# A change to a kernel

A Trainium2 kernel in raw Bass. Each change is traced through the code before it is run; then its result is given, and at the end why.

## The inputs

From the reference program:

~~~python
kernel_name = 'mk_seq_postln_d1_jaxref_r8_d94f27'
~~~

The reference program's inputs, by name, type and shape:

~~~text
L0_attn_hidden_states: float32 [1, 1024, 512]
L0_attn_in_proj_w: float32 [18560, 512]
L0_attn_conv_w: float32 [10240, 1, 4]
L0_attn_conv_b: float32 [10240]
L0_attn_dt_bias: float32 [128]
L0_attn_A_log: float32 [128]
L0_attn_D: float32 [128]
L0_attn_norm_w: float32 [8192]
L0_attn_out_proj_w: float32 [512, 8192]
L0_ffn_weight: float32 [512, 512]
L0_ffn_bias: float32 [512]
~~~

## The kernel

This version passes the check below. Parts that the changes do not touch are left out, as marked.

~~~python
from contextlib import ExitStack
import concourse.bass as bass
import concourse.mybir as mybir
import numpy as np
F32 = mybir.dt.float32
I32 = mybir.dt.int32
BF16 = mybir.dt.bfloat16
ALU = mybir.AluOpType
ACT = mybir.ActivationFunctionType
AX_X = mybir.AxisListType.X
P = 128
L, HID, NH, HD, G, NS, KC = 1024, 512, 128, 64, 8, 128, 4
DIN = NH * HD
NCH = L // P
KH = HID // P
UPG = DIN // G // P
HPG = NH // G
UNITS = G * UPG
HALF = L // 2
EPS = 1e-5
PAD = KC - 1
SPLITS = 3
SELK = SPLITS * HPG
def bank_items(v, first, last):
    items = []
    if not (last and v == UPG - 1):
        items.append("x")
    if v >= 5 or (v == 0 and not first):
        items.append("a")
    elif v and not first:
        items.append("o")
    items.append("z")
    if v in (2, 4) and not last:
        items.append("bc")
    if v == 0 and not first:
        items.append("var")
    if v == UPG - 1 and not last:
        items += ["cb", "bn"]
    return items
PROLOGUE_ITEMS = ["b", "c", "x", "cb", "bn"]
ITEMS_PER_GROUP = sum(len(bank_items(v, False, False)) for v in range(UPG))
BANK_BASE = (len(PROLOGUE_ITEMS) + sum(len(bank_items(v, True, False)) for v in range(UPG))
             - ITEMS_PER_GROUP)
EPILOGUE_ITEMS = ["a", "var"] + ["o"] * 4
def bank_count(g, v, item, first, last, nth=0):
    base = len(PROLOGUE_ITEMS) if first else ITEMS_PER_GROUP * g + BANK_BASE
    before = sum(len(bank_items(u, first, last)) for u in range(v))
    if v == UPG:
        return base + before + EPILOGUE_ITEMS.index(item) + nth + 1
    return base + before + bank_items(v, first, last).index(item) + 1
class Event:
    def __init__(self, sem, per=1, start=0):
        self.sem, self.per, self.start = sem, per, start
    def at(self, n, i=None):
        i = self.per if i is None else i + 1
        return self.per * (n - self.start) + i
def build(nc, a):
    with ExitStack() as ctx:
        def sb(name, shape, dt=F32):
            return ctx.enter_context(nc.sbuf_tensor(name, shape, dt))
        def psum(name, cols):
            return ctx.enter_context(nc.psum_tensor(name, [P, cols], F32))
        def sem(name):
            return ctx.enter_context(nc.semaphore(name))
# ... lines 65 to 67 left out
        acc = sb("acc", [P, NCH, HID])
        accg = sb("accg", [P, NCH, HID])
        raw = sb("raw", [P, 2 * HID])
        rawo = sb("rawo", [P, HID])
        ws = sb("ws", [P, 2, 2, 2, HID], BF16)
        wo = sb("wo", [P, 2, UPG, HID], BF16)
        ys = sb("ys", [P, 2, UPG, L], BF16)
        bcraw = sb("bcraw", [P, HID])
# ... lines 76 to 104 left out
        ones = sb("ones", [P, 1])
# ... lines 106 to 112 left out
        bank_full = [sem("bank0_full"), sem("bank1_full")]
        bank_free = [sem("bank0_free"), sem("bank1_free")]
        raw_in, rawo_in, par_in = sem("raw_in"), sem("rawo_in"), sem("par_in")
        bcraw_in, bcpar_in = sem("bcraw_in"), sem("bcpar_in")
        csg_in, hp_in, hpc_in = sem("csg_in"), sem("hp_in"), sem("hpc_in")
        w_hi = sem("w_hi")
        wsplit = event("wsplit", 1, -1)
# ... lines 120 to 135 left out
        states = event("states")
# ... lines 137 to 161 left out
        w_sets, wo_w, pars, bc_w, bc_pars = a["w_sets"], a["wo_w"], a["pars"], a["bc_w"], a["bc_pars"]
# ... lines 163 to 168 left out
        fw = ws[:].rearrange("p a b c n -> p (a b c n)").bitcast(F32).rearrange("p (o n) -> p o n", o=4)
        fbias = bcraw[:]
        fwx = xT[:].rearrange("p a t -> p (a t)").rearrange("p (o n) -> p o n", o=4)
        fres = [zT[:, 0:HID], zT[:, HID:]]
# ... lines 173 to 185 left out
        def fwt(s, k):
            part = ys[:, s // 2, 0:4].rearrange("p u t -> p (u t)")
            at = (s % 2) * 4 * HID + k * HID
            return part[:, at:at + HID]
        def fqt_bank(c):
            return pb[:, (c % 2) * 512:(c % 2) * 512 + 256].bitcast(BF16)
        def f_bank(c):
            return (pd[:, 0:HID], pd[:, HID:], pa[0][:], pa[1][:])[c % 4]
        stage = accg[:].rearrange("p c n -> p (c n)")
        T = [acc[:].rearrange("p c n -> p (c n)")[:, i * L:(i + 1) * L] for i in range(4)]
# ... lines 196 to 203 left out
        def over_chunks(t):
            return t.unsqueeze(1).broadcast_to([P, NCH, P])
# ... lines 206 to 215 left out
                for v in range(UPG):
                    step(g, v)
            for v in range(UPG):
                step(G - 1, v, last=True)
            after()
        block = ctx.enter_context(nc.Block())
        @block.sync
        def _(sp):
            def before():
                for i in range(2):
                    sp.dma_start(stage.rearrange("p (k t) -> p k t", k=KH)[:, 2 * i:2 * i + 2],
                                 a["hT"].rearrange("(k p) t -> p k t",
                                                   p=P)[:, 2 * i:2 * i + 2]).then_inc(hs_in[i], 16)
                    if i == 0:
                        sp.dma_start(raw[:, 0:HID], a["dt_w"]).then_inc(dtw_in, 16)
                for dst, src in ((dtb, a["dt_bias"].unsqueeze(0).broadcast_to([P, NH])),
                                 (alog, a["A_log"].unsqueeze(0).broadcast_to([P, NH])),
                                 (tri[:], a["tri"]), (e127, a["e127"]), (identf[:], a["identf"]),
                                 (identb[:], a["identb"]), (sel[:], a["sel"])):
                    sp.dma_start(dst, src).then_inc(cin, 16)
                load_bc(0, 0)
            def load_bc(g, i):
                if not (isinstance(g, int) and g == 0 and i == 0):
                    sp.wait_ge(bcw_split, 2 * g + i)
                sp.dma_start(bcraw[:], bc_w[2 * g + i]).then_inc(bcraw_in, 16)
                if i == 0:
                    if not (isinstance(g, int) and g == 0):
                        sp.wait_ge(bc_conv, 6 * g)
                    sp.dma_start(bcpar[:], bc_pars[g]).then_inc(bcpar_in, 16)
            def load_group(g):
                n = UPG * g - 1
                sp.wait_ge(pc_full.sem, pc_full.at(n))
                sp.dma_start(csg[:], cs_dram[g]).then_inc(csg_in, 16)
                sp.wait_ge(gl_lo.sem, gl_lo.at(n))
                sp.dma_start(hp[:, 0:3], hp_dram[g, :, 0:3]).then_inc(hp_in, 16)
                sp.wait_ge(scan.sem, scan.at(n))
                sp.dma_start(hp[:, 3], hp_dram[g, :, 3]).then_inc(hpc_in, 16)
            def step(g, v, prologue=False, first=False, last=False):
# ... lines 254 to 260 stand in the diff
                        if k < 2:
                            sp.dma_start(par[:, k], pars[k]).then_inc(par_in, 16)
                        if k == 1:
                            load_bc(0, 1)
                    sp.wait_ge(s_dve, SETUP_DVE_HP)
                    sp.wait_ge(s_act, SETUP_ACT)
                    for i in range(SPLITS):
                        sp.dma_start(csg[i * HPG:(i + 1) * HPG, :],
                                     csp[0:HPG, i, :]).then_inc(csg_in, 16)
                    sp.dma_start(hp[:, 0:3], hpx[:, 0, 0:3]).then_inc(hp_in, 16)
                    sp.dma_start(hp[:, 3], hpx[:, 0, 3]).then_inc(hpc_in, 16)
                    sp.dma_start(hp_dram.rearrange("g p k c h -> p g (k c h)"),
                                 hpx.rearrange("p g k c h -> p g (k c h)")).then_inc(s_hp, 16)
                    for i in range(SPLITS):
                        sp.dma_start(cs_dram[:, i * HPG:(i + 1) * HPG, :],
                                     csp[:, i, :]).then_inc(s_hp, 16)
                    return
                if v == 0 and not first:
                    load_group(g)
                if first and v == UPG - 1:
# ... lines 281 to 295 stand in the diff
                sp.dma_start(hid, a["hidden"].rearrange("(c p) n -> p c n", p=P)).then_inc(hid_in, 16)
                sp.dma_start(fbias,
                             a["ffn_bias"].unsqueeze(0).broadcast_to([P, HID])).then_inc(fbias_in, 16)
                for c in range(NCH):
                    sp.wait_ge(fo_ready, c + 1)
                    sp.dma_start(a["out"][c * P:(c + 1) * P, :], acc[:, c]).then_inc(f_out, 16)
                sp.wait_ge(f_out, 16 * NCH)
            walk(sp, step, before, after)
        @block.tensor
        def _(pe):
            def three(out, lhi, llo, rhi, rlo, start, stop):
                pe.matmul(out, lhi, rhi, start=start, stop=False)
                pe.matmul(out, lhi, rlo, start=False, stop=False)
                return pe.matmul(out, llo, rhi, start=False, stop=stop)
            def project(out, whi, wlo, half):
                for k in range(KH):
                    c, t = slice(k * P, (k + 1) * P), slice(half * HALF, (half + 1) * HALF)
                    last = three(out, whi[:, c], wlo[:, c], hs[:, 0, k, t], hs[:, 1, k, t],
                                 k == 0, k == KH - 1)
                return last
            def bank(b, count):
                if not (isinstance(count, int) and count == 1):
                    pe.wait_ge(bank_free[b], count - 1)
                return pa[b][:]
            def before():
                pe.wait_ge(s_pool, 3)
                pe.wait_ge(s_act, SETUP_ACT_W)
                pe.wait_ge(s_dve, 3)
                for c in range(NCH):
                    for k in range(KH):
                        t, h = slice(c * P, (c + 1) * P), slice(k * P, (k + 1) * P)
                        last = three(pb[:, t], hs[:, 0, k, t], hs[:, 1, k, t],
                                     ws[:, 0, 0, 0, h], ws[:, 0, 1, 0, h], k == 0, k == KH - 1)
                last.then_inc(s_pe, 1)
                for i, item in enumerate("bc"):
                    pe.wait_ge(bcw_split, i + 1)
                    for b in range(2):
                        project(bank(b, i + 1), bcw[:, 0], bcw[:, 1], b).then_inc(bank_full[b], 1)
                pe.wait_ge(wsplit.sem, wsplit.at(-1))
                for b in range(2):
                    project(bank(b, 3), ws[:, 1, 0, 0], ws[:, 1, 1, 0], b).then_inc(bank_full[b], 1)
                pe.wait_ge(s_dve, SETUP_DVE_ADT)
                for i in range(2):
                    last = pe.matmul(pc[i][:], tri[:], T[1][:, i * 512:(i + 1) * 512],
# ... lines 340 to 342 left out
                for c in range(NCH):
                    pe.transpose(pb[:, c * P:(c + 1) * P], T[2][:, c * P:(c + 1) * P], identf[:])
                for i in range(2):
                    last = pe.matmul(pd[:, i * 512:(i + 1) * 512], e127,
                                     T[2][:, i * 512:(i + 1) * 512], start=True, stop=True)
                last.then_inc(s_pe, 1)
            def cb_items(g, count_cb, count_bn):
                pe.wait_ge(bc_lo, 2 * g + 2)
                pe.wait_ge(bc_hi, 2 * g + 2)
                for b in range(2):
# ... lines 353 to 357 left out
                    last.then_inc(bank_full[b], 1)
                for b in range(2):
# ... lines 360 to 363 left out
                    last.then_inc(bank_full[b], 1)
            def step(g, v, prologue=False, first=False, last=False):
# ... lines 366 to 371 left out
                w = ws[:, v % 2]
                def broadcast(i):
# ... lines 374 to 381 left out
                    if i < 4:
                        which = sel[:, h, 0:1].broadcast_to([SELK, P])
# ... lines 384 to 401 left out
                def out_tile(b):
# ... lines 403 to 406 left out
                    if v in range(1, 5):
                        out_half(bank(b, count("o")), 2 * (v - 1) + b, 4).then_inc(bank_full[b], 1)
                    else:
                        out_half(bank(b, count("a")), 2 * ((v - 5) % UPG) + b,
                                 0).then_inc(bank_full[b], 1)
                def project_z(b):
                    project(bank(b, count("z")), w[:, 0, 1], w[:, 1, 1], b).then_inc(bank_full[b], 1)
# ... lines 414 to 417 left out
                pe.wait_ge(wsplit.sem, wsplit.at(n))
                for b in range(2):
                    if not (last and v == UPG - 1):
                        project(bank(b, count("x")), w[:, 0, 0], w[:, 1, 0], b).then_inc(bank_full[b], 1)
# ... lines 422 to 447 left out
                m.then_inc(states.sem, 1)
# ... lines 449 to 452 left out
                if v in (2, 4) and not last:
                    i = (2, 4).index(v)
                    pe.wait_ge(bcw_split, 2 * (g + 1) + i + 1)
                    for b in range(2):
                        project(bank(b, count("bc")), bcw[:, 0], bcw[:, 1], b).then_inc(bank_full[b], 1)
# ... lines 458 to 461 left out
            def out_half(out, tile, u0):
                t = slice(tile * P, (tile + 1) * P)
                for u in range(u0, u0 + 4):
                    m = three(out, ys[:, 0, u, t], ys[:, 1, u, t], wo[:, 0, u], wo[:, 1, u],
# ... lines 466 to 477 left out
            def variance(g, count):
                n = UPG * g
                pe.wait_ge(y_ssq.sem, y_ssq.at(n - 1))
                for b in range(2):
                    out = bank(b, count)
                    for c in range(4):
                        m = pe.matmul(out[:, c:c + 1], ssq[:, (4 * b + c) * P:(4 * b + c + 1) * P],
                                      ones[:], start=True, stop=True)
                    m.then_inc(bank_full[b], 1)
            def after():
                n = UNITS
# ... lines 489 to 491 left out
                for b in range(2):
                    out_half(bank(b, count("a")), NCH - 2 + b, 0).then_inc(bank_full[b], 1)
# ... lines 494 to 497 left out
                for tile in range(NCH):
                    b = tile % 2
                    out_half(bank(b, count("o", tile // 2)), tile, 4).then_inc(bank_full[b], 1)
# ... lines 501 to 522 left out
                        pe.wait_ge(acc_end, NCH)
                    if c >= 4:
                        pe.wait_ge(f_sum, c - 3)
                    for k in range(KH):
                        for s in range(SPLITS):
                            m = pe.matmul(f_bank(c), fqts[:, c % 4, k * P:(k + 1) * P], fwt(s, k),
                                          start=(k == 0 and s == 0), stop=(k == KH - 1 and s == 2))
                    m.then_inc(f_mm, 1)
                for c in range(NCH):
                    transpose_tokens(c)
                    if c:
                        linear(c - 1)
                linear(NCH - 1)
            walk(pe, step, before, after)
        @block.scalar
        def _(act):
            A = act.activation
            def before():
                for i in range(2):
                    act.wait_ge(hs_in[i], 16)
                    A(hs[:, 0, 2 * i:2 * i + 2].rearrange("p k t -> p (k t)"),
                      stage[:, 2 * i * L:(2 * i + 2) * L], ACT.Copy).then_inc(s_act, 1)
                act.wait_ge(dtw_in, 16)
                A(ws[:, 0, 0, 0], raw[:, 0:HID], ACT.Copy).then_inc(s_act, 1)
                bcw_take(0, 0)
                act.wait_ge(s_dve, SETUP_DVE_X)
                A(T[1], T[0], ACT.Abs).then_inc(s_act, 1)
                act.wait_ge(s_act, SETUP_ACT_ABS)
                A(T[1], T[1], ACT.Exp, scale=-1.0).then_inc(s_act, 1)
                act.wait_ge(cin, 16 * 7)
                A(alog, alog, ACT.Exp).then_inc(s_act, 1)
                act.wait_ge(s_pool, 2)
                set_hi(0, 1)
                act.wait_ge(bank_full[1], 1)
                bcw_take(0, 1)
                set_hi(1, 0)
                bc_take(0, 0, 1, None, True)
                bc_finish(0, 0, True)
                bc_take(0, 1, 2, None, False)
# ... lines 562 to 567 stand in the diff
                A(csp[:, 0], pb[:], ACT.Copy).then_inc(s_act, 1)
                A(by_group(3), chunk_group_head(pd[:]), ACT.Exp).then_inc(s_act, 1)
                act.wait_ge(s_dve, SETUP_DVE_DIFF)
                A(T[3], T[3], ACT.Exp).then_inc(s_act, 1)
                act.wait_ge(s_dve, SETUP_DVE_R1)
                A(csp[:, 1], res1, ACT.Copy).then_inc(s_act, 1)
                act.wait_ge(s_dve, SETUP_DVE_R2)
                A(csp[:, 2], res2, ACT.Copy).then_inc(s_act, 1)
            def set_hi(k, parity):
                act.wait_ge(raw_in, 16 * (k + 1))
                A(ws[:, parity, 0], raw[:].rearrange("p (a n) -> p a n", a=2),
                  ACT.Copy).then_inc(w_hi, 1)
            def bcw_take(g, i):
                act.wait_ge(bcraw_in, 16 * (2 * g + i + 1))
                A(bcw[:, 0], bcraw[:], ACT.Copy).then_inc(bcw_hi, 1)
            def bc_conv_in(b, i, count, g):
                act.wait_ge(bank_full[b], count)
                A(xpad[:, PAD + b * HALF:PAD + (b + 1) * HALF], pa[b][:], ACT.Copy)
                A(bcT[:, b * HALF:(b + 1) * HALF], pa[b][:], ACT.Identity,
                  bias=bcpar[:, i, KC:KC + 1], scale=bcpar[:, i, KC - 1:KC]).then_inc(bank_free[b], 1)
            def bc_take(g, i, count, n, first):
                if n is not None:
                    act.wait_ge(conv.sem, conv.at(n))
                act.wait_ge(bcpar_in, 16 * (g + 1))
                if not (first and i == 0):
                    act.wait_ge(bc_lo, 2 * g + i)
                for b in range(2):
                    bc_conv_in(b, i, count, g)
            def bc_finish(g, i, prologue=False):
                act.wait_ge(bc_conv, 3 * (2 * g + i + 1))
                A(bcT[:], bcT[:], ACT.Silu).then_inc(bc_silu, 1)
                act.wait_ge(bc_silu, 2 * g + i + 1)
                A((bT, cnext)[i][:, 0], bcT[:], ACT.Copy).then_inc(bc_hi, 1)
            def x_take(k, vk, count, b):
                if b == 0:
                    act.wait_ge(par_in, 16 * (k + 1))
                act.wait_ge(bank_full[b], count)
                A(xpad[:, PAD + b * HALF:PAD + (b + 1) * HALF], pa[b][:], ACT.Copy)
                A(xT[:, vk % 2, b * HALF:(b + 1) * HALF], pa[b][:], ACT.Identity,
                  bias=par[:, vk % 4, KC:KC + 1],
                  scale=par[:, vk % 4, KC - 1:KC]).then_inc(bank_free[b], 1)
            def wo_high(m, vm):
                act.wait_ge(rawo_in, 16 * (m + 1))
                A(wo[:, 0, vm], rawo[:], ACT.Identity, scale=par[:, vm % 4, 6:7]).then_inc(wo_hi.sem, 1)
            def keep_half(b, tile, count):
                act.wait_ge(bank_full[b], count)
                A(accg[:, tile], pa[b][:], ACT.Copy).then_inc(bank_free[b], 1)
            def bn_take(count):
                for b in range(2):
                    act.wait_ge(bank_full[b], count)
# ... lines 618 to 623 left out
            def spread(g, count):
                for b in range(2):
                    act.wait_ge(bank_full[b], count)
                    A(sd[:, 4 * b:4 * b + 4], pa[b][:, 0:4], ACT.Sqrt, bias=eps[:],
                      scale=1.0 / (DIN // G)).then_inc(bank_free[b], 1)
            def step(g, v, prologue=False, first=False, last=False):
# ... lines 630 to 649 left out
                    act.wait_ge(glm.sem, glm.at(n, i))
                    if not (first and v == 0):
                        act.wait_ge(ydiag.sem, ydiag.at(n - 1, i))
                    A(gl[:, i, 0], ex[:, i % 2], ACT.Copy).then_inc(gl_hi.sem, 1)
                x_next = not (last and v == UPG - 1)
                keep = v >= 5 or (v == 0 and not first)
                keep_tile = 2 * ((v - 5) % UPG)
                if v == 0:
                    act.wait_ge(hp_in, 16 * (g + 1))
                decay(0)
                if x_next:
                    act.wait_ge(conv.sem, conv.at(n - 1))
                    if v in (3, 5) and not last:
                        act.wait_ge(bc_conv, 3 * (2 * (g + 1) + (3, 5).index(v) + 1))
                    if not (first and v == 0):
                        act.wait_ge(y_diag.sem, y_diag.at(n - 1))
                    x_take(n + 1, v + 1, count("x"), 0)
                decay(1)
                matrix_hi(0)
                matrix_hi(1)
                if x_next:
                    x_take(n + 1, v + 1, count("x"), 1)
                if v in (2, 4) and not last:
                    act.wait_ge(ct_ready, g + 1)
                    bcw_take(g + 1, (2, 4).index(v))
                decay(2)
                decay(3)
                if keep:
                    keep_half(0, keep_tile, count("a"))
                if first and v == 1:
                    act.wait_ge(s_hp, 16 * (1 + SPLITS))
                if not (first and v == 0):
                    gate_parts(n - 1, (v - 1) % UPG)
                if keep:
                    keep_half(1, keep_tile + 1, count("a"))
                matrix_hi(2)
                matrix_hi(3)
                for b in range(2):
# ... lines 688 to 693 stand in the diff
                    act.wait_ge(conv.sem, conv.at(n))
                    A(xT[:, (v + 1) % 2], xT[:, (v + 1) % 2], ACT.Silu).then_inc(x_ready.sem, 1)
                if not (first and v == 0):
                    act.wait_ge(y_ssq.sem, y_ssq.at(n - 1))
                for b in range(2):
                    act.wait_ge(pc_full.sem, pc_full.at(n, 4 + b))
                    A(eb[:, b * HALF:(b + 1) * HALF], pc[b][:], ACT.Exp).then_inc(ebd.sem, 1)
                act.wait_ge(scan.sem, scan.at(n))
                if not (first and v == 0):
                    act.wait_ge(yoff.sem, yoff.at(n - 1))
                A(sts[:, 0, 1:].rearrange("p c n -> p (c n)"),
                  st[:, 1:].rearrange("p c n -> p (c n)"), ACT.Copy).then_inc(st_hi.sem, 1)
                if v in (2, 4) and not last:
                    bc_take(g + 1, (2, 4).index(v), count("bc"), n, False)
                if v == 0 and not first:
                    spread(g, count("var"))
                if v == UPG - 1 and not last:
                    bn_take(count("bn"))
            def after():
                n = UNITS
                def count(item, nth=0):
                    return bank_count(G - 1, UPG, item, False, True, nth)
                for b in range(2):
                    keep_half(b, NCH - 2 + b, count("a"))
                gate_parts(n - 1, UPG - 1)
                spread(G, count("var"))
                def roots(i, h, stat, done):
                    act.wait_ge(stat, 4 * (h + 1))
                    A(half(root[i], h), means(i, h)[:, :, 1], ACT.Sqrt, bias=eps[:]).then_inc(done, 1)
                def normed(i, h, out, ready, done):
                    act.wait_ge(ready, h + 1)
                    for c in range(4 * h, 4 * h + 4):
                        A(out[:, c], acc[:, c], ACT.Identity, bias=column(nmr[i], c),
                          scale=column(rs[i], c)).then_inc(done, 1)
                def scaled(h):
                    act.wait_ge(fx_scale, h + 1)
                    for c in range(4 * h, 4 * h + 4):
                        A(hid[:, c], accg[:, c], ACT.Copy, scale=column(finv, c)).then_inc(fx_scaled, 1)
                def part(s, k):
                    src, ready, done = ((pc[k % 2][:], fw_tr, fw_p0), (fres[k % 2], fw_r1, fw_p1),
                                        (fres[k % 2], fw_r2, fw_p2))[s]
                    act.wait_ge(ready, k + 1)
                    A(fwt(s, k), src, ACT.Copy).then_inc(done, 1)
# ... lines 737 to 756 left out
        def _(dve):
# ... lines 758 to 762 left out
            def before():
# ... lines 764 to 772 left out
                chain(dve.tensor_tensor(ws[:, 0, 1, 0], raw[:, 0:HID], ws[:, 0, 0, 0], ALU.subtract))
                dve.wait_ge(s_pe, 1)
                dve.wait_ge(cin, 16 * 7)
                chain(dve.tensor_tensor(chunks(T[0]), chunks(pb[:]), over_chunks(dtb), ALU.add))
                assert made[0] == SETUP_DVE_X
                dve.wait_ge(s_act, SETUP_ACT_A)
                chain(dve.tensor_scalar(T[2], T[1], 2.0, None, ALU.add))
                chain(dve.reciprocal(T[2], T[2]))
                chain(dve.tensor_tensor(T[2], T[2], T[1], ALU.mult))
                chain(dve.tensor_tensor(T[3], T[2], T[2], ALU.mult))
                chain(dve.tensor_scalar(T[1], T[3], 1.0 / 19, None, ALU.mult))
                for d in (17, 15, 13, 11, 9, 7, 5, 3):
                    if d == 11:
                        bc_conv_of(0, 0, 1)
                    chain(dve.scalar_tensor_tensor(T[1], T[1], 1.0 / d, T[3], ALU.add, ALU.mult))
                chain(dve.scalar_tensor_tensor(T[1], T[1], 1.0, T[2], ALU.add, ALU.mult))
                chain(dve.tensor_scalar(T[0], T[0], 0.0, None, ALU.max))
                chain(dve.scalar_tensor_tensor(T[0], T[1], 2.0, T[0], ALU.mult, ALU.add))
                chain(dve.scalar_tensor_tensor(chunks(T[1]), chunks(T[0]), -1.0, over_chunks(alog),
                                               ALU.mult, ALU.mult))
# ... lines 793 to 795 left out
                chain(dve.tensor_copy(T[2][:, 0:512], pc[0][:]))
                chain(dve.tensor_copy(T[2][:, 512:], pc[1][:]))
# ... lines 798 to 801 left out
                chain(dve.tensor_tensor(T[3], pd[:], T[2], ALU.subtract))
# ... lines 803 to 808 left out
                chain(dve.tensor_copy(by_group(0), chunk_group_head(T[0])))
                chain(dve.tensor_tensor(by_group(1), chunk_group_head(T[0]), chunk_group_head(T[3]),
                                        ALU.mult))
                chain(dve.tensor_copy(by_group(2), chunk_group_head(T[2])))
                assert made[0] == SETUP_DVE_HP
            def conv_taps(dst, taps, ev_sem, base, between=()):
                for j in range(PAD):
                    i = PAD - 1 - j
                    dve.scalar_tensor_tensor(dst, xpad[:, i:i + L], taps[:, i:i + 1], dst, ALU.mult,
# ... lines 818 to 831 left out
            def cb_take(g, count):
                for b in range(2):
                    dve.wait_ge(bank_full[b], count)
                    m = dve.tensor_tensor(cbm[:, 4 * b:4 * b + 4],
                                          pa[b][:].rearrange("p (c n) -> p c n", c=4),
                                          tri[:].unsqueeze(1).broadcast_to([P, 4, P]), ALU.mult)
# ... lines 838 to 843 left out
            def gate_diag(m, vm):
# ... lines 845 to 848 left out
                dve.scalar_tensor_tensor(yt[:], xT[:, vm % 2], par[:, vm % 4, 5:6], pd[:], ALU.mult,
                                         ALU.add).then_inc(y_diag.sem, 1)
            def wo_low(m, vm):
                dve.wait_ge(wo_hi.sem, wo_hi.at(m))
                dve.scalar_tensor_tensor(wo[:, 1, vm], rawo[:], par[:, vm % 4, 6:7],
                                         wo[:, 0, vm], ALU.mult, ALU.subtract).then_inc(wo_lo.sem, 1)
            def decay_off(m):
                dve.wait_ge(yoff.sem, yoff.at(m))
                dve.wait_ge(ebd.sem, ebd.at(m))
                dve.tensor_tensor(eb[:, P:], pb[:, P:], eb[:, P:], ALU.mult).then_inc(y_off.sem, 1)
# ... lines 859 to 862 left out
            def gate(m, z_count):
# ... lines 864 to 866 left out
                dve.tensor_tensor(yt[:], yt[:], zT[:], ALU.mult).then_inc(y_gate.sem, 1)
            def join_halves(tile, b, count):
                dve.wait_ge(bank_full[b], count)
                dve.tensor_tensor(accg[:, tile], accg[:, tile], pa[b][:], ALU.add).then_inc(bank_free[b], 1)
            def add_out(tile, b, count):
                join_halves(tile, b, count)
                dve.wait_ge(bank_free[b], count)
                dve.scalar_tensor_tensor(acc[:, tile], accg[:, tile], rstd[:, tile:tile + 1],
                                         acc[:, tile], ALU.mult, ALU.add).then_inc(acc_end, 1)
# ... lines 876 to 880 left out
            def step(g, v, prologue=False, first=False, last=False):
# ... lines 882 to 891 left out
                def times(kind, dst, ev, used):
                    if started:
                        dve.wait_ge(used.sem, used.at(n - 1))
                    dve.tensor_tensor(dst[:].rearrange("p (c h d) -> p c h d", c=NCH, h=2),
                                      pb[:].rearrange("p (c h d) -> p c h d", c=NCH, h=2),
                                      hp[:, kind, :, 2 * v:2 * v + 2].unsqueeze(3)
                                      .broadcast_to([P, NCH, 2, HD]), ALU.mult).then_inc(ev.sem, 1)
                def times_hi(part, src, ready, hi, used):
# ... lines 900 to 902 left out
                    dve.tensor_copy(part[:, 0].rearrange("p c n -> p (c n)"), src[:]).then_inc(hi.sem, 1)
                def matrix(i):
                    dve.wait_ge(expd.sem, expd.at(n, i))
                    dve.tensor_tensor(ex[:, i % 2], ex[:, i % 2],
                                      cbm[:, 4 * (i % 2):4 * (i % 2) + 4].rearrange("p c n -> p (c n)"),
                                      ALU.mult).then_inc(glm.sem, 1)
# ... lines 909 to 914 left out
                if v == 0:
                    for b in range(2):
                        dve.wait_ge(bank_free[b], len(PROLOGUE_ITEMS) - 1 if first else
# ... lines 918 to 936 left out
                times_hi(xd, xdf, xd_f, xd_hi, states)
# ... lines 938 to 945 left out
                def scan_start():
                    if v == 0:
                        dve.wait_ge(hpc_in, 16 * (g + 1))
                    dve.wait_ge(states.sem, states.at(n))
# ... lines 950 to 952 left out
                def scan_next(c):
                    dve.wait_ge(scan.sem, scan.at(n, c - 1))
                    for h in range(2):
                        r = slice(h * HD, (h + 1) * HD)
                        m = dve.scalar_tensor_tensor(
                            st[:, c + 1, r], st[:, c, r], hp[:, 3, c, 2 * v + h:2 * v + h + 1],
                            pb[:, c * P + h * HD:c * P + (h + 1) * HD], ALU.mult, ALU.add)
# ... lines 960 to 975 left out
            def after():
                n = UNITS
# ... lines 978 to 985 left out
                E, N = xdf[:, 0:HID], xdf[:, HID:]
                def to_grid(out, src, done):
                    magic = 1.5 * 2.0 ** 22
                    link(dve.tensor_scalar(E.bitcast(I32), src.bitcast(I32), 0x7F800000, None,
                                           ALU.bitwise_and))
                    link(dve.tensor_scalar(E, E, 1.0, None, ALU.max))
                    link(dve.scalar_tensor_tensor(N, E, -2.0 ** -23, src, ALU.mult, ALU.add))
                    link(dve.scalar_tensor_tensor(N, E, magic, N, ALU.mult, ALU.add))
                    dve.scalar_tensor_tensor(out, E, magic, N, ALU.mult, ALU.subtract).then_inc(done, 1)
                def scales(amax, top, scale, inv, neg):
                    link(dve.tensor_scalar(scale, amax, top, 1.0 / 6.0, ALU.min, ALU.mult))
                    link(dve.tensor_scalar(neg, scale, -1.0, None, ALU.mult))
# ... lines 998 to 1006 left out
                def norm_scales(i, h, rooted, done):
                    dve.wait_ge(rooted, h + 1)
                    link(dve.reciprocal(half(rs[i], h), half(root[i], h)))
                    dve.scalar_tensor_tensor(half(nmr[i], h), means(i, h)[:, :, 0], -1.0,
                                             half(rs[i], h), ALU.mult, ALU.mult).then_inc(done, 1)
# ... lines 1012 to 1033 left out
                def token_sum(c):
                    dve.wait_ge(f_mm, c + 1)
                    dve.wait_ge(fx_bias, c + 1)
                    dve.scalar_tensor_tensor(acc[:, c], f_bank(c), column(fneg, c), accg[:, c],
                                             ALU.mult, ALU.add).then_inc(f_sum, 1)
# ... lines 1039 to 1043 left out
                scales(wmax, 3.0e38, wscale, winv, wneg).then_inc(fw_scale, 1)
                rstd_take(G, bank_count(G - 1, UPG, "var", False, True))
                for tile in range(NCH):
                    add_out(tile, tile % 2, bank_count(G - 1, UPG, "o", False, True, tile // 2))
                    if tile < 4:
                        dve.wait_ge(fw_scaled, tile + 1)
                        if tile:
                            dve.wait_ge(fw_grid, tile)
                        to_grid(fwx[:, tile], fwx[:, tile], fw_grid)
                    if tile:
                        stat1(tile - 1)
                    if tile == 4:
                        norm_scales(0, 0, n1_root, n1_ready)
                    if tile == 6:
                        token_scales(0)
                stat1(NCH - 1)
                norm_scales(0, 1, n1_root, n1_ready)
                token_grid(0)
                token_grid(1)
                token_scales(1)
                rest1(0)
                rest1(1)
                token_grid(2)
                rest1(2)
                rest1(3)
                token_grid(3)
                for c in range(4):
                    token_grid(4 + c)
                    token_sum(c)
                token_sum(4)
                token_sum(5)
                norm_scales(1, 0, n2_root, n2_ready)
                token_sum(6)
                token_sum(7)
                norm_scales(1, 1, n2_root, n2_ready)
            walk(dve, step, before, after)
        @block.gpsimd
        def _(pool):
            def before():
# ... lines 1083 to 1094 stand in the diff
            def split_bc(g, i):
                pool.wait_ge(bcw_hi, 2 * g + i + 1)
                pool.tensor_tensor(bcw[:, 1], bcraw[:], bcw[:, 0], ALU.subtract).then_inc(bcw_split, 1)
            def bc_low(g, i):
                pool.wait_ge(bc_hi, 2 * g + i + 1)
                pool.tensor_tensor((bT, cnext)[i][:, 1], bcT[:], (bT, cnext)[i][:, 0],
                                   ALU.subtract).then_inc(bc_lo, 1)
            def add_out(g, tile, b, count):
                if tile == 0:
                    pool.wait_ge(rstd_ready, g)
                pool.wait_ge(bank_free[b], count)
                pool.tensor_tensor(accg[:, tile], accg[:, tile],
                                   rstd[:, tile:tile + 1].broadcast_to([P, HID]),
                                   ALU.mult).then_inc(acc_scaled, 1)
                pool.wait_ge(acc_scaled, NCH * (g - 1) + tile + 1)
                pool.tensor_tensor(acc[:, tile], acc[:, tile], accg[:, tile],
                                   ALU.add).then_inc(acc_sum, 1)
            def add_off(m):
                pool.wait_ge(y_off.sem, y_off.at(m))
                pool.wait_ge(y_diag.sem, y_diag.at(m))
                pool.tensor_tensor(yt[:, P:], yt[:, P:], eb[:, P:], ALU.add).then_inc(y_sum.sem, 1)
            def gate_low(m, vm):
                pool.wait_ge(y_hi.sem, y_hi.at(m))
                pool.tensor_tensor(ys[:, 1, vm], yt[:], ys[:, 0, vm], ALU.subtract).then_inc(y_lo.sem, 1)
            def gate_sum(m, vm):
                pool.wait_ge(y_sq.sem, y_sq.at(m))
                if vm == 0:
                    pool.tensor_tensor(ssq[:], eb[:], ones[:].broadcast_to([P, L]),
                                       ALU.mult).then_inc(y_ssq.sem, 1)
                else:
                    pool.wait_ge(y_ssq.sem, y_ssq.at(m - 1))
                    pool.tensor_tensor(ssq[:], ssq[:], eb[:], ALU.add).then_inc(y_ssq.sem, 1)
            def step(g, v, prologue=False, first=False, last=False):
# ... lines 1128 to 1148 stand in the diff
                    pool.wait_ge(hi.sem, hi.at(n))
                    pool.tensor_tensor(part[:, 1].rearrange("p c n -> p (c n)"), f[:],
                                       part[:, 0].rearrange("p c n -> p (c n)"),
                                       ALU.subtract).then_inc(lo.sem, 1)
                    if f is xdf and not (first and v == 0):
                        gate_low(n - 1, (v - 1) % UPG)
                if not (first and v == 0):
                    gate_sum(n - 1, (v - 1) % UPG)
                if v in (3, 5) and not last:
                    bc_low(g + 1, (3, 5).index(v))
# ... lines 1159 to 1164 stand in the diff
                gate_sum(UNITS - 1, UPG - 1)
                def by_scale(out, w, column, done):
                    pool.tensor_tensor(out.rearrange("p (q i) -> p q i", i=P),
                                       w.rearrange("p (q i) -> p q i", i=P),
                                       column.unsqueeze(2).broadcast_to([P, 4, P]),
                                       ALU.mult).then_inc(done, 1)
                pool.wait_ge(fw_scale, 1)
                for o in range(4):
                    by_scale(fwx[:, o], fw[:, o], winv[:, 4 * o:4 * o + 4], fw_scaled)
                pool.wait_ge(hid_in, 16)
                for c in range(NCH):
                    pool.wait_ge(acc_end, c + 1)
                    pool.tensor_tensor(acc[:, c], acc[:, c], hid[:, c], ALU.add).then_inc(res_sum, 1)
                    if c < 4:
                        pool.wait_ge(fw_grid, c + 1)
                        by_scale(fw[:, c], fwx[:, c], wneg[:, 4 * c:4 * c + 4], fw_quant)
                pool.wait_ge(fbias_in, 16)
                for k in range(KH):
                    pool.wait_ge(fw_p1, k + 1)
                    pool.tensor_tensor(fres[k % 2], fres[k % 2], fwt(1, k),
                                       ALU.subtract).then_inc(fw_r2, 1)
                    for c in (2 * k, 2 * k + 1):
                        pool.wait_ge(fx_scaled, c + 1)
                        pool.tensor_tensor(accg[:, c], accg[:, c], fbias, ALU.add).then_inc(fx_bias, 1)
            walk(pool, step, before, after)
def kernel(L0_attn_hidden_states, L0_attn_in_proj_w, L0_attn_conv_w, L0_attn_conv_b, L0_attn_dt_bias,
           L0_attn_A_log, L0_attn_D, L0_attn_norm_w, L0_attn_out_proj_w, L0_ffn_weight, L0_ffn_bias):
    import concourse.bacc as bacc
    from concourse.bass_utils import run_bass_kernel_spmd
    import ml_dtypes
    f32 = np.float32
    hidden = np.asarray(L0_attn_hidden_states)[0]
    w = np.asarray(L0_attn_in_proj_w)
# ... lines 1198 to 1204 stand in the diff
    taps = np.concatenate([np.asarray(L0_attn_conv_w)[:, 0, :],
                           np.asarray(L0_attn_conv_b)[:, None]], axis=1).reshape(-1, P, KC + 1)
    pars = np.zeros((UNITS, P, 8), f32)
    pars[:, :, 0:KC + 1] = taps[:UNITS]
    pars[:, :, 5] = np.repeat(np.asarray(L0_attn_D), HD).reshape(UNITS, P)
    pars[:, :, 6] = np.asarray(L0_attn_norm_w).reshape(UNITS, P)
    bc_pars = np.stack([taps[UNITS:UNITS + G], taps[UNITS + G:]], axis=2)
    e127 = np.zeros((P, P), f32)
    e127[P - 1] = 1.0
# ... lines 1214 to 1220 stand in the diff
        "identf": np.eye(P, dtype=f32), "identb": np.eye(P).astype(ml_dtypes.bfloat16),
        "tri": np.triu(np.ones((P, P), f32)), "e127": e127, "sel": sel,
    }
    ins = {k: np.ascontiguousarray(x) for k, x in ins.items()}
    nc = bacc.Bacc("TRN2", target_bir_lowering=False, num_devices=1)
    aps = {k: nc.dram_tensor("in_" + k, x.shape, mybir.dt.from_np(x.dtype), kind="ExternalInput").ap()
           for k, x in ins.items()}
    aps["out"] = nc.dram_tensor("out", (L, HID), F32, kind="ExternalOutput").ap()
    aps["hp_dram"] = nc.dram_tensor("hp_dram", (G, P, 4, NCH, HPG), F32, kind="Internal").ap()
    aps["cs_dram"] = nc.dram_tensor("cs_dram", (G, SELK, L), BF16, kind="Internal").ap()
    build(nc, aps)
    r = run_bass_kernel_spmd(nc, [{"in_" + k: x for k, x in ins.items()}], core_ids=[0])
    return r.results[0]["out"].reshape(1, L, HID)
~~~

## The check

Each version is built for the chip and then run in the instruction-level simulator with its race detector on. The run must end, and the outputs must be finite and agree with the reference within bounds. A version can fail by a data race, a semaphore race, a deadlock, NaN or inf, wrong values, a read of memory that it has not written, or a refusal by the build. The simulator fills memory that was never written with NaN and refuses most reads of bytes that still belong to an earlier tile.

## Change 1, to the kernel above

~~~diff
--- before.py
+++ after.py
@@ -254,7 +254,7 @@
                 n = UPG * g + v
                 if prologue:
                     sp.wait_ge(s_dve, 3)
-                    for k in range(3):
+                    for k in range(4):
                         if k:
                             sp.wait_ge(wsplit.sem, k)
                         sp.dma_start(raw[:], w_sets[k]).then_inc(raw_in, 16)
@@ -281,15 +281,15 @@
                     sp.wait_ge(s_hp, 16 * (1 + SPLITS))
                 if v in (0, 3) and not last:
                     load_bc(g + 1, (0, 3).index(v))
-                if not (last and v == UPG - 1):
-                    sp.wait_ge(wsplit.sem, wsplit.at(n + 1))
-                    sp.dma_start(raw[:], w_sets[n + 3]).then_inc(raw_in, 16)
                 if not (first and v == 0):
                     sp.wait_ge(wo_lo.sem, wo_lo.at(n - 1))
                 sp.dma_start(rawo[:], wo_w[n]).then_inc(rawo_in, 16)
                 if not (last and v >= UPG - 2):
                     sp.wait_ge(conv.sem, conv.at(n, 0))
                     sp.dma_start(par[:, (v + 2) % 4], pars[n + 2]).then_inc(par_in, 16)
+                if not (last and v >= UPG - 4):
+                    sp.wait_ge(wsplit.sem, wsplit.at(n + 2))
+                    sp.dma_start(raw[:], w_sets[n + 4]).then_inc(raw_in, 16)
             def after():
                 sp.wait_ge(bank_full[1], bank_count(G - 1, UPG - 1, "z", False, True))
                 sp.dma_start(fw, a["ffn_w"].rearrange("(c p) n -> p c n", p=P)).then_inc(fw_in, 16)
@@ -562,6 +562,7 @@
                 bc_finish(0, 1, True)
                 x_take(0, 0, 3, 0)
                 x_take(0, 0, 3, 1)
+                set_hi(2, 1)
                 act.wait_ge(conv.sem, conv.at(-1))
                 A(xT[:, 0], xT[:, 0], ACT.Silu).then_inc(x_ready.sem, 1)
                 act.wait_ge(s_pe, 3)
@@ -688,6 +689,8 @@
                     act.wait_ge(bank_full[b], count("z"))
                     A(zT[:, b * HALF:(b + 1) * HALF], pa[b][:], ACT.Silu).then_inc(bank_free[b], 1)
                 wo_high(n, v)
+                if not (last and v >= UPG - 3):
+                    set_hi(n + 3, v % 2)
                 if v in (3, 5) and not last:
                     bc_finish(g + 1, (3, 5).index(v))
                 if x_next:
@@ -1083,12 +1086,8 @@
                 pool.memset(xpad[:, 0:PAD], 0.0).then_inc(s_pool, 1)
                 pool.memset(eps[:], EPS).then_inc(s_pool, 1)
                 pool.memset(ones[:], 1.0).then_inc(s_pool, 1)
-            def split_set(k, parity, hi_too=True):
+            def split_set(k, parity):
                 src = raw[:].rearrange("p (a n) -> p a n", a=2)
-                if hi_too:
-                    pool.wait_ge(raw_in, 16 * (k + 1))
-                    pool.tensor_tensor(ws[:, parity, 0], src, ones[:].unsqueeze(2)
-                                       .broadcast_to([P, 2, HID]), ALU.mult).then_inc(w_hi, 1)
                 pool.wait_ge(w_hi, k + 1)
                 pool.tensor_tensor(ws[:, parity, 1], src, ws[:, parity, 0],
                                    ALU.subtract).then_inc(wsplit.sem, 1)
@@ -1128,21 +1127,18 @@
                 n = UPG * g + v
                 if prologue:
                     split_bc(0, 0)
-                    split_set(0, 1, False)
+                    split_set(0, 1)
                     split_bc(0, 1)
-                    split_set(1, 0, False)
+                    split_set(1, 0)
                     bc_low(0, 0)
                     bc_low(0, 1)
+                    split_set(2, 1)
                     pool.wait_ge(s_dve, SETUP_DVE_HP)
                     pool.wait_ge(s_act, SETUP_ACT)
                     pool.memset(acc[:], 0.0).then_inc(s_pool, 1)
                     return
                 if not (first and v == 0):
                     add_off(n - 1)
-                if not (last and v == UPG - 1):
-                    if first and v == 0:
-                        pool.wait_ge(bank_full[1], len(PROLOGUE_ITEMS))
-                    split_set(n + 2, (v + 1) % 2)
                 if v in (2, 4) and not last:
                     split_bc(g + 1, (2, 4).index(v))
                 for part, f, hi, lo in ((xd, xdf, xd_hi, xd_lo), (xs, xsf, xs_hi, xs_lo)):
@@ -1159,6 +1155,8 @@
                 if v in range(1, 5) and not first:
                     for b in range(2):
                         add_out(g, 2 * (v - 1) + b, b, bank_count(g, v, "o", first, last))
+                if not (last and v >= UPG - 3):
+                    split_set(n + 3, v % 2)
             def after():
                 add_off(UNITS - 1)
                 gate_low(UNITS - 1, UPG - 1)
@@ -1198,7 +1196,7 @@
     tiles = w.reshape(-1, P, KH, P).transpose(0, 3, 2, 1).reshape(-1, P, HID)
     z_t, x_t, b_t, c_t = 0, UNITS, 2 * UNITS, 2 * UNITS + G
     wo = np.ascontiguousarray(np.asarray(L0_attn_out_proj_w).T).reshape(UNITS, P, HID)
-    sets = np.zeros((UNITS + 2, P, 2, HID), f32)
+    sets = np.zeros((UNITS + 1, P, 2, HID), f32)
     sets[:UNITS, :, 0] = tiles[x_t:x_t + UNITS]
     sets[1:UNITS + 1, :, 1] = tiles[z_t:z_t + UNITS]
     bc_w = np.stack([tiles[b_t:b_t + G], tiles[c_t:c_t + G]], axis=1).reshape(2 * G, P, HID)
@@ -1214,7 +1212,7 @@
     sel = np.repeat(np.tile(np.eye(HPG, dtype=f32), (SPLITS, 1))[:, :, None], HD,
                     axis=2).astype(ml_dtypes.bfloat16)
     ins = {
-        "hT": hidden.T, "hidden": hidden, "w_sets": sets.reshape(UNITS + 2, P, 2 * HID), "wo_w": wo,
+        "hT": hidden.T, "hidden": hidden, "w_sets": sets.reshape(UNITS + 1, P, 2 * HID), "wo_w": wo,
         "bc_w": bc_w, "pars": pars, "bc_pars": bc_pars, "dt_w": tiles[-1],
         "dt_bias": np.asarray(L0_attn_dt_bias), "A_log": np.asarray(L0_attn_A_log),
         "ffn_w": np.asarray(L0_ffn_weight), "ffn_bias": np.asarray(L0_ffn_bias),
~~~

### Trace

1. The diff, hunk by hunk.
- SP prologue: the `raw` load loop runs `range(4)` instead of `range(3)`. It touches `raw`, `raw_in` and `wsplit`.
- SP step: the load of set n+3 behind `wsplit.at(n + 1)` goes. A load of set n+4 behind `wsplit.at(n + 2)` is added at the end, guarded by `not (last and v >= UPG - 4)`.
- Act `before`: `set_hi(2, 1)` is added after the two `x_take` calls, writing `ws[:, 1, 0]` and incrementing `w_hi`.
- Act step: `set_hi(n + 3, v % 2)` is added after `wo_high`, guarded by `not (last and v >= UPG - 3)`.
- Pool `split_set`: the hi part (multiply by `ones`, increment of `w_hi`) goes.
- Pool prologue and step: `split_set(2, 1)` is added. The split of n+2 and its `bank_full[1]` wait go. `split_set(n + 3, v % 2)` is added at the end of the step, under the same `UPG - 3` guard.
- Host: `sets` shrinks from UNITS+2 to UNITS+1 entries, in two places.

2. Constants. DIN = 128*64 = 8192, UPG = 8192/8/128 = 8, UNITS = 64. Set k holds x tile k and z tile k-1, by `sets[:UNITS, :, 0]` and `sets[1:UNITS + 1, :, 1]`. `wsplit = event("wsplit", 1, -1)` gives at(n) = (n+1)+1 = n+2. PE step n reads `w = ws[:, v % 2]`: x of unit n+1 and z of unit n, which is set n+1. Its wait value n+2 means sets 0..n+1 are split.

3. Does the parity of the new split match? Set 1 is in parity 0 (step 0) and set 2 in parity 1 (step 1). Set n+3 is read by step n+2, parity (v+2)%2 = v%2, and UPG is even, so group edges agree. Parity matches.

4. Can Act overwrite `ws[:, v % 2]` while PE still reads set n+1? Before `set_hi`, Act runs `act.wait_ge(bank_full[b], count("z"))` for both b. `bank_items` puts "x" before "z". PE issues both x projections and then z, and the Trainium skill's TensorE page states that matmuls start and complete in program order. All reads are then over. Pool's lo write waits `pool.wait_ge(w_hi, k + 1)`, behind the same event. In the prologue, `x_take(0, 0, 3, 0)` and `(…, 1)` wait both banks at 3, the projections from `ws[:, 1]`. Both overwrites are ordered.

5. Can `raw` be overwritten early? Prologue trip k=3 waits `wsplit.sem` at 3: sets 0, 1 and 2 split. A split follows Act's hi pass by `w_hi`, so both readers are done. In step n the wait is at(n+2) = n+4, so sets 0..n+3 are split before set n+4 lands. For n=0: value 4, set 4 loads; n=30: value 34, set 34. `raw` is protected.

6. `w_hi` now rises only on Act, one per set and in set order: `set_hi(0,1)`, `(1,0)`, `(2,1)`, then 3 onward. Pool's value k+1 names exactly one increment. `raw_in` at 16*(k+1) sees one load in flight, since each load waits the previous split. No ambiguity there.

7. Does the longer SP prologue block something Act needs before `set_hi(2, 1)`? Trip 3 stalls SP until Pool splits set 2. Act's earlier calls need `par_in` 16 and the bc loads. `par` 0 and 1 and `load_bc(0, 1)` are issued in trips 0 and 1, before the stall. Pool's `bc_low(0, 0)` and `bc_low(0, 1)` precede `split_set(2, 1)` and need only Act's `bc_finish`, also earlier. Set 2 itself is loaded in trip 2. No printed cycle arises.

8. In a middle step, SP ends step n waiting for split n+3. Act's `set_hi(n+3)` follows z of step n and `wo_high(n)`, whose `rawo` was issued earlier in the same SP step. `par` n+2 is also issued before the stall. PE step n+1 needs only set n+2, split at the end of step n-1. The stall clears on the lines shown.

9. Last trips. Does every set that PE waits for arrive? Loads: the prologue gives 0..3. Steps with v <= 3 of the last group load up to n=59, set 63; v=4 (n=60, set 64) is excluded by `v >= UPG - 4`. Act and Pool: the prologue handles 0..2. Steps n=0..60 handle 3..63, and v=5 (n=61, set 64) is excluded by `v >= UPG - 3`. `walk` passes `last=True` for all of `step(G - 1, v, last=True)`, so the exclusion is real. `wsplit` then ends at 3 + 61 = 64.

10. PE at n=63, v=7 executes `pe.wait_ge(wsplit.sem, wsplit.at(n))`, at step level; the x projection beneath it carries a `last` guard, the wait does not. The value is 63+2 = 65, against a final 64. Check against the old code: two prologue splits plus n=0..62 gave 65, and the last split was set 64, so the count fits the passing kernel. Set 64 is `sets[64]`, holding z of unit 63, which `project_z` needs. It still exists in the shrunken array but nothing loads or splits it. Pool's `split_set` is the only printed increment of `wsplit.sem`.

11. Effect: PE stops in its last step, before z of unit 63. Act waits `bank_full[b]` for that z, DVE and Pool follow, and SP's `after` waits `bank_full[1]` for "z" of the last unit. Nothing outside this chain can raise `wsplit`.

12. Remaining places. The new `split_set` operands are SBUF tensors on Pool, a legal subtract as before; Act's copies are the existing form. The `fw` load over `ws` waits for the last z, so it never starts. The host shrink has no out-of-range index, as the highest loaded set is 63.

13. Weighing: the overlaps in `ws` and `raw` close by steps 4 and 5. The missing set 64 is certain on every schedule: PE waits for 65 where 64 is the final count. The forecast is a hang in the last unit.

Verdict before the run: it deadlocks (chance of passing: 3 in 100).

### Result

The version deadlocked.

~~~text
DeadlockException: Deadlock detected!
simulate(): machine quiescent with 6 timeline(s) still parked — deadlock:
  The program has branches, so an instruction said to be still to come may never run.
  Core 0: PE is stuck at I-5692 (EventSemaphore, just before kernel.py:386): wsplit (Sem113) is 64 and must be >= 65. Everything found on this core that adds to it has run; PL I-11685 (TensorTensor, kernel.py:1092) is the last in program order.
  Core 0: SP is stuck at I-449 (DMACopy, kernel.py:295): bank1_full (Sem101) is 224 and must be >= 226. PE I-5758 (Matmult, kernel.py:309) would add 1, but comes 59 instructions after I-5692, where PE is stuck; 7 more instructions would add to it.
  Core 0: PL is stuck at I-11711 (EventSemaphore, just before kernel.py:1114): y_off (Sem145) is 62 and must be >= 63. DVE I-10820 (TensorTensor, kernel.py:861) would add 1, but comes 2 instructions after I-10817, where DVE is stuck; 1 more instruction would add to it.
  Core 0: ACT is stuck at I-8492 (EventSemaphore, just before kernel.py:645): pc_full (Sem132) is 378 and must be >= 379. PE I-5693 (Matmult, kernel.py:386) would add 1, but comes 1 instruction after I-5692, where PE is stuck; 5 more instructions would add to it.
  Core 0: DVE is stuck at I-10817 (TensorTensor, kernel.py:909): expd (Sem134) is 252 and must be >= 253. ACT I-8498 (Activation, kernel.py:649) would add 1, but comes 5 instructions after I-8492, where ACT is stuck; 3 more instructions would add to it.
~~~

## Trying a fix

Step 10 found this: PE's `wsplit` is 64 and must be >= 65, since set 64, z of unit 63, is never loaded or split. A repair has to supply its load on SP, hi pass on Act and split on Pool, so all three end guards move by one step.

~~~diff
--- before.py
+++ after.py
@@ -288,5 +288,5 @@
                     sp.wait_ge(conv.sem, conv.at(n, 0))
                     sp.dma_start(par[:, (v + 2) % 4], pars[n + 2]).then_inc(par_in, 16)
-                if not (last and v >= UPG - 4):
+                if not (last and v >= UPG - 3):
                     sp.wait_ge(wsplit.sem, wsplit.at(n + 2))
                     sp.dma_start(raw[:], w_sets[n + 4]).then_inc(raw_in, 16)
@@ -690,5 +690,5 @@
                     A(zT[:, b * HALF:(b + 1) * HALF], pa[b][:], ACT.Silu).then_inc(bank_free[b], 1)
                 wo_high(n, v)
-                if not (last and v >= UPG - 3):
+                if not (last and v >= UPG - 2):
                     set_hi(n + 3, v % 2)
                 if v in (3, 5) and not last:
@@ -1156,5 +1156,5 @@
                     for b in range(2):
                         add_out(g, 2 * (v - 1) + b, b, bank_count(g, v, "o", first, last))
-                if not (last and v >= UPG - 3):
+                if not (last and v >= UPG - 2):
                     split_set(n + 3, v % 2)
             def after():
~~~

SP now loads set 64 at n=60, behind `wsplit` 64. Act and Pool handle it at n=61 in parity 1, which PE reads at n=63. `wsplit` ends at 3 + 62 = 65, and index 64 is the last of the 65 entries. The overwrite follows z of unit 61, as in earlier steps. The remaining risk is a fault in the last steps or the FFN tail that the hang hid; it looks small. Chance of passing: 92 in 100.

The patched version passed the check.

The pass confirms that moving the three end guards by one step brings set 64 in and lets PE's last step go on; no second fault showed in the last steps or the tail. The patch cures the fault. It adds no wait of a new kind and keeps the whole change, with one more load, hi pass and split. The three guards were tested together, and the patched version was not run on a chip.

## Why change 1 failed

The rule comes from the code: load, hi pass and split must each reach every set that PE waits for, and PE's `pe.wait_ge(wsplit.sem, wsplit.at(n))` has no guard for the tail. Before the change, `if not (last and v == UPG - 1)` let Pool split set n+2 up to n=62, which is set 64, and two prologue splits plus 63 made up the count.

A chip would hang too (not run): the Trainium skill's debugging page lists unsatisfiable semaphore waits as a cause of hangs.

The trace in hindsight. The forecast of a deadlock was right. Step 10 decided it, with the count of step 9.

Step 11 is false where it says "Act waits `bank_full[b]` for that z": Act is stuck earlier, at I-8492, on `pc_full` 378 against 379, which PE I-5693 would raise. DVE waits on `expd` and Pool on `y_off`. SP's wait on `bank1_full`, 224 against 226, is as step 11 says.

The recounts in steps 2, 5, 9 and 10 hold. The run reached the last unit, so the prologue and middle trips of steps 7 and 8 did not lock up, and the patched version ran through them to the end. Step 10 rested on a printed wait; the call sites of `project_z` are left out, but the stall does not depend on them.

To carry over. When a change moves the prefetch of a set by one step, recount the first and last index for load, convert and split separately, and compare the final total with the largest value any consumer waits for, since a consumer's wait may lack the tail guard.
